# A change to a kernel

A Trainium2 kernel in raw Bass. Each change is traced through the code before it is run; then its result is given, and at the end why.

## The inputs

The reference program's inputs, by name, type and shape:

~~~text
L0_attn_hidden_states: float32 [4, 512, 128]
L0_attn_Wq: float32 [128, 128]
L0_attn_bq: float32 [128]
L0_attn_Wk: float32 [128, 128]
L0_attn_bk: float32 [128]
L0_attn_Wv: float32 [128, 128]
L0_attn_bv: float32 [128]
L0_attn_Wo: float32 [128, 128]
L0_attn_bo: float32 [128]
L0_attn_Weq: float32 [128, 128]
L0_attn_beq: float32 [128]
L0_attn_Wek: float32 [128, 128]
L0_attn_bek: float32 [128]
L0_attn_amp_w: float32 [16, 128]
L0_attn_amp_b: float32 [16]
L0_attn_ph_w: float32 [16, 128]
L0_attn_ph_b: float32 [16]
L0_attn_mix_w: float32 [16, 8, 8]
L0_attn_mix_b: float32 [16, 8]
L0_attn_ln_g: float32 [128]
L0_attn_ln_b: float32 [128]
L0_ffn_kernel: bfloat16 [128, 128]
L0_ffn_input_scale: float32 [1]
L0_ffn_kernel_scale: float32 [1]
L0_ffn_bias: bfloat16 [128]
~~~

## The kernel

This version passes the check below. Parts that the changes do not touch are left out, as marked.

~~~python
import concourse.bass as bass
from concourse import mybir
from contextlib import ExitStack
import math
fp32 = mybir.dt.float32
bf16 = mybir.dt.bfloat16
u32 = mybir.dt.uint32
ALU = mybir.AluOpType
ACT = mybir.ActivationFunctionType
B, S, D, H = 4, 512, 128, 16
HD = D // H
P = 128
NT = S // P
GH = 4
NG = H // GH
CH = 8
R = 2 * HD
TERMS = 6
KR = TERMS * R
MP = 3
SUP, DECAY, ENT, EPS = 0.3, 0.1, 0.5, 1e-5
SCALE = 1.0 / math.sqrt(HD)
NEG = -3.0e38
GROUPS = ((0, 3), (3 * R, 2), (5 * R, 1))
def attention_block(nc, hs, hsT, wqk, bqk, fac_q, fac_k, wv, wv_nat, mixbd, bv_col, mixb, wap, bap,
# ... lines 26 to 28 left out
    with ctx:
        def sb(name, shape, dt=fp32):
            return ctx.enter_context(nc.sbuf_tensor(name, shape, dt))
        def pb(name):
            return ctx.enter_context(nc.psum_tensor(name, [P, 512], fp32))
        def sem(name):
            return ctx.enter_context(nc.semaphore(name))
        hsT_sb = sb("hsT_sb", [P, B * S])
        hs_sb = sb("hs_sb", [P, B * NT, D])
# ... lines 38 to 44 left out
        bo_sb = sb("bo_sb", [P, D])
        g_sb = sb("g_sb", [P, D])
        b_sb = sb("b_sb", [P, D])
# ... lines 48 to 51 left out
        ss_sb = sb("ss_sb", [P, 1])
        fb_sb = sb("fb_sb", [P, D], bf16)
        id_sb = sb("id_sb", [P, P])
        idb_sb = sb("idb_sb", [P, P], bf16)
        fix_sb = sb("fix_sb", [P, P])
        km_sb = sb("km_sb", [P, 2])
# ... lines 58 to 63 left out
        Kst = sb("Kst", [P, NG, 2, GH, S], bf16)
        Kd = sb("Kd", [P, 2, 2, S], bf16)
# ... lines 66 to 72 left out
        PT = sb("PT", [P, 2, GH, S])
        V = sb("V", [P, B * NT, H, HD])
        Vst = sb("Vst", [P, 2, NT, GH, 32])
        CT = sb("CT", [P, NG, S])
        by_tile = lambda x: x[:, 0:NT * S].rearrange("p (t n) -> p t n", t=NT)
        on_diagonal = lambda x: x[:, :].rearrange("p (t n) -> p t n", t=NT)[:, :, 0:P]
        fixed, fixed_diag = by_tile(fixed_all), on_diagonal(fixed_all)
# ... lines 80 to 88 left out
        def lent(n):
            at[0] += n
            return early[:, at[0] - n:at[0]]
# ... lines 92 to 96 left out
        VS = [x.rearrange("p (i n) -> p i n", n=2 * D) for x in
              (Qst[:, NG - 1, :, :, :].rearrange("p f j n -> p (f j n)").bitcast(fp32),
               Rm[:, 1, :, :, :].rearrange("p j t n -> p (j t n)"))]
        HALF = B * NT // 2
        rden = sb("rden", [P, NT, H])
        x1 = sb("x1", [P, NT, D])
        x2 = sb("x2", [P, NT, D])
        st = sb("st", [P, NT, 6])
        mv = sb("mv", [P, NT, 2])
        ve = sb("ve", [P, NT])
        rstd = sb("rstd", [P, NT])
        q1 = sb("q1", [P, NT, D])
        q2 = sb("q2", [P, NT, D])
        cn = q1
        cnT = q2[:, :, :].rearrange("p t n -> p (t n)")
        xb = sb("xb", [P, NT, D], bf16)
        xq = sb("xq", [P, NT, D], bf16)
        xqT = sb("xqT", [P, S], bf16)
        SB = [pb(f"SB{i}") for i in range(3)]
        EB = pb("EB")
        ST = [pb("ST0"), pb("ST1")]
        CB = pb("CB")
        MB = pb("MB")
        VP = [CB, SB[2]]
        MBh = MB[:, :].bitcast(bf16)
        in_first = sem("in_first")
        in_rest = sem("in_rest")
        in_late = sem("in_late")
# ... lines 125 to 137 left out
        stacks_in = [sem(f"stacks_in{i}") for i in range(NG)]
        kd_ready = sem("kd_ready")
        e_ready = sem("e_ready")
        fixed_ready = sem("fixed_ready")
        s_ready = sem("s_ready")
# ... lines 143 to 152 left out
        ct_copied = sem("ct_copied")
        vp_ready = sem("vp_ready")
        vp_copied = sem("vp_copied")
        vprep = sem("vprep")
        vact = sem("vact")
        v_mixed = sem("v_mixed")
        c_pe = sem("c_pe")
        c_dve = sem("c_dve")
        c_pool = sem("c_pool")
        c_act = sem("c_act")
        k_dve = sem("k_dve")
        out_done = sem("out_done")
        passed = sem("passed")
        PE_C, DVE_C, POOL_C, ACT_C = 8, 59, 9, 2
        LAG = 6
        MAXIMA_AT = (0, 2)
        CONTEXT_AT = [(3, 0), (3, 2), (4, 0), (5, 3)]
        NORMED_AT, OUTPUT_AT, QUANTIZED_AT, FFN_AT = (6, 2), (7, 1), (13, 3), (14, 1)
        def piece(b, k):
            return 4 * b + (k - 1)
        def hold(eng, s, value):
            if isinstance(value, int):
                if value > 0:
                    eng.wait_ge(s, value)
            else:
                eng.wait_ge(s, value)
        def hold_apart(eng, s, value):
            hold(eng, s, value)
            if not isinstance(value, int):
                eng.sem_inc(passed, 1)
        block = ctx.enter_context(nc.Block())
        NFIRST, NREST, NLATE = 5, 12, 10
        LOADS = 8
        @block.sync
        def _(sp):
            def take(s, dst, src):
                sp.dma_start(dst, src).then_inc(s, 16)
# ... lines 190 to 207 left out
            def take_late():
                take(in_late, kern_sb[:, :], kern)
                take(in_late, sc_sb[:, 0:1], s_in.partition_broadcast(P))
                take(in_late, sc_sb[:, 1:2], s_k.partition_broadcast(P))
                for h_ in range(2):
                    take(in_late, hs_sb[:, h_ * 8:h_ * 8 + 8, :], hs.rearrange("(i p) d -> p i d", p=P)[:, h_ * 8:h_ * 8 + 8, :])
                take(in_late, wo_sb[:, :], wo)
                take(in_late, bo_sb[:, :], bo.partition_broadcast(P))
                take(in_late, g_sb[:, :], ln_g.partition_broadcast(P))
                take(in_late, b_sb[:, :], ln_b.partition_broadcast(P))
                take(in_late, fb_sb[:, :], fbias.partition_broadcast(P))
            def store(what, b, k, s):
                sp.dma_start(scratch[b, k % 2, k // 2].rearrange("f p r h n -> (r h) (f p) n"),
                             what.rearrange("p f a n -> p (f a) n")).then_inc(s, 16)
            def store_parts(b, k):
                hold_apart(sp, parts_ready, piece(b, k))
                store(parts[:, :, :, :], b, k, parts_stored)
# ... lines 225 to 260 left out
            def write_out(b):
                hold_apart(sp, c_dve, DVE_C * b + DVE_C)
                sp.dma_start(out[b].rearrange("(t p) d -> p t d", p=P), x1[:, :, :]).then_inc(out_done, 16)
            def body(b, first=False, last=False):
                for c in range(NG):
                    if not last:
                        store_parts(b + 1, c)
                    if not last or c == 0:
                        load_stacks(b, c + 3)
                if not first:
                    write_out(b - 1)
# ... lines 272 to 278 left out
        def _(pe):
            mm = nc.tensor.matmul
            def project(b, k, wait_sem, wait_value, bank=MB, done=proj_ready):
                hold(pe, wait_sem, wait_value)
                mm(bank[:, :], wqk_sb[:, k, :], hsT_sb[:, bass.ds(b * S, S)] if not isinstance(b, int)
                   else hsT_sb[:, b * S:b * S + S], start=True, stop=True).then_inc(done, 1)
            def entangled(b, c, j):
                g = c % NG
                if j == 0:
                    hold(pe, stacks_in[g], (LOADS * 16) * b + (LOADS * 16) * (1 + c // NG))
                hold(pe, kd_ready, 32 * b + (8 * c + 2 * j + 2))
                hold(pe, fixed_ready, 16 * b + (4 * c + j))
                for t in range(NT):
                    tile = slice(t * P, t * P + P)
                    e = mm(EB[:, tile], Qst[0:KR, g, 0, j, tile], Kd[0:KR, j % 2, 1, tile], start=True, stop=True)
                e.then_inc(e_ready, 1)
            def scores(b, c, j, t):
                g = c % NG
                tile = slice(t * P, t * P + P)
                i = 4 * j + t
                hold(pe, r_ready, 64 * b + (16 * c + (i - 2 if i else 0)))
                bank = SB[i % 3]
                s = mm(bank[:, tile], Qst[0:KR, g, 0, j, tile], Kd[0:KR, j % 2, 0, tile], start=True, stop=True)
                if t > 0:
                    s = mm(bank[:, 0:t * P], Qst[0:KR, g, 0, j, tile], Kst[0:KR, g, 0, j, 0:t * P],
                           start=True, stop=True)
                if t < NT - 1:
                    s = mm(bank[:, (t + 1) * P:S], Qst[0:KR, g, 1, j, tile],
                           Kst[0:KR, g, 1, j, (t + 1) * P:S], start=True, stop=True)
                s.then_inc(s_ready, 1)
            KM = KR + MP
            def scores_t(b, c, t, j):
                g = c % NG
                if t == 0 and j == 0:
                    hold(pe, mrows_in, 128 * b + 32 * (c + 1))
                    if isinstance(b, int) and b == c == 0:
                        pe.wait_ge(ones_set, 16 * (NG - 1))
                        pe.wait_ge(const_set, 5)
                    hold(pe, rm_ready, 16 * b + 4 * (c + 1))
                tile = slice(t * P, t * P + P)
                hold(pe, exp_ready, 64 * b + (16 * c + 4 * t + j - 1))
                bank = ST[j % 2]
                s = mm(bank[:, tile], Rm[:, c % 2, j, t, :], id_sb[:, :], start=True, stop=True, is_transpose=True)
                if t < NT - 1:
                    s = mm(bank[:, (t + 1) * P:S], Kst[0:KM, g, 0, j, tile], Qst[0:KM, g, 0, j, (t + 1) * P:S],
                           start=True, stop=True)
                if t > 0:
                    s = mm(bank[:, 0:t * P], Kst[0:KM, g, 1, j, tile], Qst[0:KM, g, 1, j, 0:t * P],
                           start=True, stop=True)
                s.then_inc(st_ready, 1)
            def contexts(b, c, t):
                if t == 0:
                    hold(pe, v_ready, 4 * b + (c + 1))
                    hold(pe, ct_copied, 4 * b + c)
                hold(pe, exp_ready, 64 * b + (16 * c + 4 * t + 4))
                for j in range(GH):
                    m = mm(CB[32 * j:32 * j + 32, :], Vst[:, c % 2, t, j, :], PT[:, t % 2, j, :],
                           start=(t == 0), stop=(t == NT - 1))
                m.then_inc(pv_ready, 1)
            def maxima_t(b, c, first):
                hold(pe, msplit, 16 * b + 4 * (c + 1))
                if first and c == 0:
                    hold(pe, early_split, 1)
                if not first and c in (1, 2):
                    hold(pe, c_dve, DVE_C * (b - 1) + (6, 9)[c - 1])
                mm(MBh[:, 0:P], mparts[:, :], idb_sb[:, :],
                   start=True, stop=True, is_transpose=True).then_inc(mt_ready, 1)
            def ending(b, slot, i):
                n = lambda x: PE_C * b + x
                after_dve = lambda x: hold(pe, c_dve, DVE_C * b + x)
                if (slot, i) in CONTEXT_AT:
                    t = CONTEXT_AT.index((slot, i))
                    if t == 0:
                        hold(pe, ct_copied, 4 * b + 4)
                    if t > 0:
                        after_dve(2 * t)
                    for g in range(NG):
                        m = mm(MB[:, g * P:g * P + P], CT[:, g, t * P:t * P + P], id_sb[:, :],
                               start=True, stop=True, is_transpose=True)
                    m.then_inc(c_pe, 1)
                if (slot, i) == NORMED_AT:
                    after_dve(8)
                    for t in range(NT):
                        m = mm(MB[:, t * P:t * P + P], cn[:, t, :], id_sb[:, :], start=True, stop=True, is_transpose=True)
                    m.then_inc(c_pe, 1)
                if (slot, i) == OUTPUT_AT:
                    hold(pe, c_act, ACT_C * b + 1)
                    for t in range(NT):
                        m = mm(MB[:, t * P:t * P + P], cnT[:, t * P:t * P + P], wo_sb[:, :], start=True, stop=True)
                    m.then_inc(c_pe, 1)
                if (slot, i) == QUANTIZED_AT:
                    after_dve(44)
                    for t in range(NT):
                        m = mm(MBh[:, t * P:t * P + P], xq[:, t, :], idb_sb[:, :], start=True, stop=True, is_transpose=True)
                    m.then_inc(c_pe, 1)
                if (slot, i) == (15, 3):
                    after_dve(45)
                if (slot, i) == FFN_AT:
                    hold(pe, c_act, ACT_C * b + 2)
                    for t in range(NT):
                        m = mm(MB[:, t * P:t * P + P], xqT[:, t * P:t * P + P], kq_sb[:, :], start=True, stop=True)
                    m.then_inc(c_pe, 1)
            pe.wait_ge(in_first, 16 * NFIRST)
            for k in range(4):
# ... lines 383 to 409 left out
            def step(b, c, t, first, last):
                for i in range(NT):
                    if not (last and c == NG - 1):
                        scores(b, c + 1, t, i)
                    n_ = 4 * (c + 1) + t + 1
                    if i == 3 and not (last and n_ >= H):
                        entangled(b, n_ // 4, n_ % 4)
                    k = 4 * t + i - LAG
                    if not (first and c == 0 and k < 0):
                        scores_t(b, c - (k < 0), k % 16 // 4, k % 4)
                    if i == 0 and not (first and c == 0 and t < 3):
                        contexts(b, c - (t < 3), (t - 3) % NT)
                    if (t, i) == MAXIMA_AT:
                        maxima_t(b, c, first)
                    if (t, i) == (1, 0) and not last:
                        project(b + 1, c, mt_copied, 4 * b + (c + 1))
                    if (t, i) == (1, 3) and not last:
                        hold(pe, proj_copied, piece(b + 1, c))
                    if not first:
                        ending(b - 1, 4 * c + t, i)
            def body(b, first=False, last=False):
                for c in range(NG):
                    for t in range(NT):
                        step(b, c, t, first, last)
# ... lines 434 to 440 left out
                scores_t(B - 1, NG - 1, k // 4, k % 4)
            contexts(B - 1, NG - 1, 2)
            contexts(B - 1, NG - 1, 3)
            for slot in range(16):
                for i in range(4):
                    ending(B - 1, slot, i)
        @block.scalar
        def _(act):
            def copy_proj(b, k, bank=MB):
                hold(act, proj_ready, piece(b, k))
                hold(act, faced_ready, piece(b, k) - 1)
                nc.scalar.activation(proj[:, :], bank[:, :], ACT.Identity, bias=bqk_sb[:, k:k + 1])\
                    .then_inc(proj_copied, 1)
            def cast_hi(b, k):
                hold(act, faced_ready, piece(b, k))
                hold(act, parts_stored, 64 * b + 16 * (k - 2))
                nc.scalar.activation(parts[:, :, 0, :], faced[:, :, :], ACT.Copy).then_inc(hi_ready, 1)
            def cast_mid(b, k):
                hold(act, left_ready, piece(b, k))
                nc.scalar.activation(parts[:, :, 1, :], faced[:, :, :], ACT.Copy).then_inc(mid_ready, 1)
            def place_maxima(b, c):
                hold(act, mt_copied, 4 * b + (c + 1))
                for f in range(2):
                    act.dma_start(Qst[KR:KR + MP, c, f, :, :].rearrange("p j n -> p (j n)"), mrows[:, :])\
                        .then_inc(mrows_in, 16)
            def exps(b, c, t, j):
                if j == 0:
                    hold(act, pv_ready, 16 * b + (4 * c + t - 1))
                hold(act, st_ready, 64 * b + (16 * c + 4 * t + j + 1))
                nc.scalar.activation(PT[:, t % 2, j, :], ST[j % 2][:, :], ACT.Exp).then_inc(exp_ready, 1)
            def copy_contexts(b, c):
                hold(act, pv_ready, 16 * b + 4 * (c + 1))
                if c == 0:
                    hold(act, c_pe, PE_C * b - 4)
                nc.scalar.activation(CT[:, c % NG, :], CB[:, :], ACT.Copy).then_inc(ct_copied, 1)
            def ending(b, slot):
                if slot == 7:
                    hold(act, c_pe, PE_C * b + 5)
                    nc.scalar.activation(cnT[:, :], MB[:, :], ACT.Copy).then_inc(c_act, 1)
                if slot == 14:
                    hold(act, c_pe, PE_C * b + 7)
                    nc.scalar.activation(xqT[:, :], MBh[:, 0:S], ACT.Copy).then_inc(c_act, 1)
            act.wait_ge(in_first, 16 * NFIRST)
            copy_proj(0, 2, SB[0])
            cast_hi(0, 2)
            copy_proj(0, 3, SB[1])
            cast_mid(0, 2)
            cast_hi(0, 3)
            cast_mid(0, 3)
            act.wait_ge(vprep, 4)
            co = lambda i: co_sb[:, i, :].rearrange("p (i h) -> p i h", h=H)
            nc.scalar.activation(co(0), ap_sb[:, :, 0:H], ACT.Exp, scale=-1.0).then_inc(vact, 1)
            nc.scalar.activation(co(1), ap_sb[:, :, H:2 * H], ACT.Tanh).then_inc(vact, 1)
            act.wait_ge(vact, 2)
            nc.scalar.activation(co_sb[:, 2, :], co_sb[:, 1, :], ACT.Sin, scale=math.pi).then_inc(vact, 1)
            act.wait_ge(const_set, 2)
            act.wait_ge(vprep, 5)
            nc.scalar.activation(co_sb[:, 3, :], co_sb[:, 3, :], ACT.Sin, scale=-math.pi, bias=halfpi[:, :])\
                .then_inc(vact, 1)
            def body(b, first=False, last=False):
                for c in range(NG):
                    for t in range(NT):
                        if not first:
                            ending(b - 1, 4 * c + t)
                        for j in range(GH):
                            k = 4 * t + j - LAG
                            if not (first and c == 0 and k < 0):
                                exps(b, c - (k < 0), k % 16 // 4, k % 4)
                            if (t, j) == (2, 1) and not (first and c == 0):
                                copy_contexts(b, c - 1)
                            if (t, j) == (0, 2):
                                place_maxima(b, c)
                            if not last and (t, j) == (1, 0):
                                copy_proj(b + 1, c)
                            if not last and (t, j) == (2, 0):
                                cast_hi(b + 1, c)
                            if not last and (t, j) == (3, 0):
                                cast_mid(b + 1, c)
# ... lines 519 to 528 left out
        def _(pool):
# ... lines 530 to 538 left out
            def split(b, k, step):
              if step == 0:
                hold(pool, proj_copied, piece(b, k))
                hold(pool, parts_ready, piece(b, k) - 1)
                both = proj[:, :].unsqueeze(1).broadcast_to([P, 2, S])
                nc.gpsimd.tensor_tensor(faced[:, :, :], both, fac_sb[k % 2][:, :, :], ALU.mult)\
                    .then_inc(faced_ready, 1)
              if step == 1:
                hold(pool, hi_ready, piece(b, k))
                nc.gpsimd.tensor_tensor(faced[:, :, :], faced[:, :, :], parts[:, :, 0, :], ALU.subtract)\
                    .then_inc(left_ready, 1)
              if step == 2:
                hold(pool, mid_ready, piece(b, k))
                nc.gpsimd.tensor_tensor(parts[:, :, 2, :], faced[:, :, :], parts[:, :, 1, :], ALU.subtract)\
                    .then_inc(parts_ready, 1)
            def less_maxima(b, c, j):
                g = c % NG
                hold(pool, r_ready, 16 * (4 * b) + (16 * c + 4 * j + 4))
                hold(pool, st_ready, 16 * (4 * b) + 16 * (c - 1))
                m = mx[:, g % 2, NT * j:NT * j + NT].unsqueeze(2).broadcast_to([P, NT, P])
                nc.gpsimd.tensor_tensor(Rm[:, g % 2, j, :, :], scored_diag[j % 2], m, ALU.subtract).then_inc(rm_ready, 1)
            def place_values(b, c):
                hold_apart(pool, pv_ready, 16 * b + 4 * (c - 1))
                if isinstance(b, int):
                    src = V[:, b * NT:b * NT + NT, c * GH:c * GH + GH, :]
                else:
                    src = V[:, bass.ds(b * NT, NT), c * GH:c * GH + GH, :]
                pool.tensor_copy(Vst[:, c % 2, :, :, 0:HD], src).then_inc(v_ready, 1)
            def ending(b, slot):
                def reciprocal_root(before, n):
                    hold_apart(pool, c_dve, DVE_C * b + before)
                    pool.tensor_scalar(ve[:, :], mv[:, :, 1], EPS, None, ALU.add).then_inc(c_pool, 1)
                    hold(pool, c_pool, POOL_C * b + n)
                    nc.gpsimd.tensor_tensor(rstd[:, :], ve[:, :], neghalf[:, :], ALU.pow).then_inc(c_pool, 1)
                rows = lambda x: x[:, :].unsqueeze(1).broadcast_to([P, NT, D])
                if slot == 8:
                    reciprocal_root(18, 1)
                if slot == 10:
                    hold(pool, c_dve, DVE_C * b + 22)
                    nc.gpsimd.tensor_tensor(x1[:, :, :], x1[:, :, :], rows(g_sb), ALU.mult).then_inc(c_pool, 1)
                    hold(pool, c_pool, POOL_C * b + 3)
                    nc.gpsimd.tensor_tensor(x1[:, :, :], x1[:, :, :], rows(b_sb), ALU.add).then_inc(c_pool, 1)
                    hold_apart(pool, c_pool, POOL_C * b + 4)
                    h_ = hs_sb[:, b * NT:b * NT + NT, :] if isinstance(b, int) else hs_sb[:, bass.ds(b * NT, NT), :]
                    nc.gpsimd.tensor_tensor(x1[:, :, :], x1[:, :, :], h_, ALU.add).then_inc(c_pool, 1)
                if slot == 11:
                    reciprocal_root(30, 6)
                if slot == 15:
                    reciprocal_root(55, 8)
            for k in (2, 3):
                for step in range(3):
                    split(0, k, step)
# ... lines 591 to 615 left out
            def body(b, first=False, last=False):
                for c in range(NG):
                    for j in range(GH):
                        if not first:
                            ending(b - 1, 4 * c + j)
                        if j == 0:
                            place_values(b, c)
                            if not last:
                                split(b + 1, c, 0)
                        if not (last and c == NG - 1):
                            less_maxima(b, c + 1, j)
                        if j in (1, 2) and not last:
                            split(b + 1, c, j)
# ... lines 629 to 635 left out
        def _(dve):
# ... lines 637 to 642 left out
            def early(ins):
                n_early[0] += 1
                ins.then_inc(early_split, 1)
                dve.wait_ge(early_split, n_early[0])
# ... lines 647 to 671 left out
            def link(ins):
                chain[0] += 1
                ins.then_inc(vprep, 1)
                dve.wait_ge(vprep, chain[0])
# ... lines 676 to 685 left out
            def klink(ins):
                kk[0] += 1
                ins.then_inc(k_dve, 1)
                dve.wait_ge(k_dve, kk[0])
            klink(v.tensor_copy(idb_sb[:, :], id_sb[:, :]))
            def quantize(dst, src, a, t1, t2, scale, step, part=(0, 9), n=None, base=0, settle=None):
                if n is not None and part[0] > 0:
                    n[0] = base + part[0]
                    settle()
                bits = lambda x: x.bitcast(u32)
                for k in range(*part):
                    if k == 0:
                        step(v.tensor_scalar(a, src, scale, None, ALU.mult))
                    if k == 1:
                        step(v.tensor_scalar(bits(t1), bits(a), 0x7F800000, None, ALU.bitwise_and))
                    if k == 2:
                        step(v.tensor_scalar(t1, t1, 2.0 ** -6, 1.5 * 2.0 ** 20, ALU.max, ALU.mult))
                    if k == 3:
                        step(v.tensor_tensor(a, a, t1, ALU.add))
                    if k == 4:
                        step(v.tensor_tensor(a, a, t1, ALU.subtract))
                    if k == 5:
                        step(v.tensor_tensor(t1, a, a, ALU.mult))
                    if k == 6:
                        step(v.tensor_scalar(t1, t1, 448.0 ** 2, 3e38, ALU.is_gt, ALU.mult))
                    if k == 7:
                        step(v.tensor_scalar(t1, t1, 3e38, 0.0, ALU.mult, ALU.mult))
                    if k == 8:
                        step(v.tensor_tensor(dst, a, t1, ALU.add))
            QUANTIZE_AT = ((0, 2), (2, 5), (5, 7), (7, 9))
            def quantize_kernel():
                dve.wait_ge(in_late, 16 * NLATE)
                klink(v.reciprocal(rs_sb[:, :], sc_sb[:, :]))
                klink(v.tensor_tensor(ss_sb[:, :], sc_sb[:, 0:1], sc_sb[:, 1:2], ALU.mult))
                quantize(kq_sb[:, :], kern_sb[:, :], q1[:, 0, :], q2[:, 0, :], None, rs_sb[:, 1:2], klink)
            def k_stacks(b, c, j):
                g = c % NG
                if j == 0:
                    hold(dve, stacks_in[g], (LOADS * 16) * b + (LOADS * 16) * (1 + c // NG))
                hold(dve, s_ready, 64 * b + (16 * c + 4 * j - 4))
                for s in range(2):
                    v.tensor_scalar(Kd[0:KR, j % 2, s, :], Kst[0:KR, g, 0, j, :], km_sb[0:KR, s:s + 1], None, ALU.mult)\
                        .then_inc(kd_ready, 1)
            def fix_diagonal(b, c, j):
                hold(dve, e_ready, 16 * b + (4 * c + j + 1))
                hold(dve, r_ready, 64 * b + (16 * c + 4 * j))
                v.tensor_tensor(fixed_diag, EB[:, :].rearrange("p (t n) -> p t n", t=NT), bc(fix_sb), ALU.mult)\
                    .then_inc(fixed_ready, 1)
            def complete(b, c, j, t):
                g = c % NG
                hold_apart(dve, s_ready, 64 * b + (16 * c + 4 * j + t + 1))
                if t == 0:
                    hold_apart(dve, fixed_ready, 16 * b + (4 * c + j + 1))
                    hold_apart(dve, rm_ready, 16 * b + (4 * c + j - 1))
                v.tensor_tensor_reduce(out=scored[j % 2][:, t, :], in0=SB[(4 * j + t) % 3][:, :], in1=fixed[:, t, :], scale=1.0,
                                       scalar=NEG, op0=ALU.add, op1=ALU.max,
                                       accum_out=mx[:, g % 2, NT * j + t:NT * j + t + 1]).then_inc(r_ready, 1)
# ... lines 743 to 756 left out
            def copy_maxima(b, c):
                hold(dve, mt_ready, 4 * b + (c + 1))
                hold(dve, mrows_in, 128 * b + 32 * c)
                v.tensor_copy(mrows[:, :], MBh[0:MP * GH * NT, 0:P]).then_inc(mt_copied, 1)
            def ending(b, slot, i):
                n = [0]
                done = lambda x: DVE_C * b + x
                def step(ins, chained=True):
                    n[0] += 1
                    ins.then_inc(c_dve, 1)
                    if chained:
                        settle()
                def settle():
                    hold_apart(dve, c_dve, done(n[0]))
                def stats(x, at):
                    n[0] = at
                    settle()
                    for t in range(NT):
                        step(v.bn_stats(st[:, t, :], x[:, t, :]), False)
                def aggregate(at):
                    n[0] = at
                    settle()
                    for t in range(NT):
                        step(v.bn_aggr(mv[:, t, :], st[:, t, :]), False)
                def normalize(dst, x, at, ready):
                    n[0] = at
                    settle()
                    hold_apart(dve, c_pool, POOL_C * b + ready)
                    for t in range(NT):
                        step(v.tensor_scalar(dst[:, t, :], x[:, t, :], mv[:, t, 0:1], rstd[:, t:t + 1],
                                             ALU.subtract, ALU.mult), False)
                product = MB[:, :].rearrange("p (t n) -> p t n", t=NT)
                here = (slot, i)
                if here in ((3, 1), (3, 3), (4, 0), (6, 0)):
                    t = ((3, 1), (3, 3), (4, 0), (6, 0)).index(here)
                    hold(dve, c_pe, PE_C * b + t + 1)
                    parts_ = MB[:, :].rearrange("p (h n) -> p h n", n=32)
                    n[0] = 2 * t
                    v.reciprocal(rden[:, t, :], parts_[:, :, HD]).then_inc(c_dve, 1)
                    n[0] += 1
                    hold(dve, c_dve, done(n[0]))
                    step(v.tensor_tensor(cn[:, t, :].rearrange("p (h d) -> p h d", d=HD), parts_[:, :, 0:HD],
                                         rden[:, t, :].unsqueeze(2).broadcast_to([P, H, HD]), ALU.mult), False)
                if here == (7, 3):
                    hold(dve, c_pe, PE_C * b + 6)
                    hold(dve, out_done, 16 * b + 16)
                    n[0] = 8
                    step(v.tensor_tensor(x1[:, :, :], product, bc(bo_sb), ALU.add))
                    h_ = hs_sb[:, b * NT:b * NT + NT, :] if isinstance(b, int) else hs_sb[:, bass.ds(b * NT, NT), :]
                    step(v.tensor_tensor(x1[:, :, :], x1[:, :, :], h_, ALU.add), False)
                if here == (8, 1):
                    stats(x1, 10)
                if here == (8, 2):
                    aggregate(14)
                if here == (9, 1):
                    normalize(x1, x1, 18, 2)
                if here == (11, 0):
                    hold_apart(dve, c_pool, POOL_C * b + 5)
                    stats(x1, 22)
                if here == (11, 1):
                    aggregate(26)
                if here == (11, 3):
                    normalize(x2, x1, 30, 7)
                if slot == 12:
                    if i == 0:
                        n[0] = 34
                        settle()
                        step(v.tensor_copy(xb[:, :, :], x2[:, :, :]))
                    quantize(xq[:, :, :], xb[:, :, :], q1[:, :, :], q2[:, :, :], None, rs_sb[:, 0:1], step,
                             QUANTIZE_AT[i], n, 35, settle)
                if here == (14, 3):
                    hold(dve, c_pe, PE_C * b + PE_C)
                    n[0] = 44
                    step(v.tensor_scalar(xb[:, :, :], product, ss_sb[:, 0:1], None, ALU.mult))
                    step(v.tensor_tensor(xb[:, :, :], xb[:, :, :], bc(fb_sb), ALU.add))
                    step(v.tensor_tensor(x2[:, :, :], x2[:, :, :], xb[:, :, :], ALU.add), False)
                if here == (15, 0):
                    stats(x2, 47)
                if here == (15, 1):
                    aggregate(51)
                if here == (15, 3):
                    normalize(x1, x2, 55, 9)
            k_stacks(0, 0, 0)
            for j in range(GH):
                fix_diagonal(0, 0, j)
# ... lines 842 to 846 left out
            def body(b, first=False, last=False):
                for c in range(NG):
                    more = not (last and c == NG - 1)
                    for j in range(GH):
                        n_ = 4 * (c + 1) + j + 1
                        if more:
                            fix_diagonal(b, c + 1, j)
                        for t in range(NT):
                            if more:
                                complete(b, c + 1, j, t)
                            if j == 0 and t == 1:
                                copy_maxima(b, c)
                            if t == 1 and not (last and n_ >= H):
                                k_stacks(b, n_ // 4, n_ % 4)
                            if not first:
                                ending(b - 1, 4 * c + j, t)
                    if more:
                        split_maxima(b, c + 1)
                    if first and c == 0:
                        quantize_kernel()
            body(0, first=True)
            with dve.Fori(1, B - 1) as b:
                body(b)
            body(B - 1, last=True)
            for slot in range(16):
                for i in range(4):
                    ending(B - 1, slot, i)
def _constants(np):
# ... lines 875 to 887 left out
def kernel(**inputs):
# ... lines 889 to 895 left out
    def chunked(x, kind):
        return x.reshape(H // CH, CH, HD, *x.shape[1:]).swapaxes(1, 2)
    def rows(plain, entangled):
        x = np.concatenate([chunked(plain, 0), chunked(entangled, 1)], axis=1)
        return x.reshape(H // CH, P, *x.shape[3:])
# ... lines 901 to 918 left out
    args = {n.removeprefix("in_"): nc.dram_tensor(n, x.shape, mybir.dt.from_np(x.dtype), kind="ExternalInput").ap()
            for n, x in arrays.items()}
    scratch = nc.dram_tensor("stacks", (B, 2, H // CH, 2, 3, R, CH, S), bf16, kind="Internal").ap()
    out = nc.dram_tensor("out", (B, S, D), fp32, kind="ExternalOutput").ap()
# ... lines 923 to 926 left out
~~~

## The check

Each version is built for the chip and then run in the instruction-level simulator with its race detector on. The run must end, and the outputs must be finite and agree with the reference within bounds. A version can fail by a data race, a semaphore race, a deadlock, NaN or inf, wrong values, a read of memory that it has not written, or a refusal by the build. The simulator fills memory that was never written with NaN and refuses most reads of bytes that still belong to an earlier tile.

## Change 1, to the kernel above

~~~diff
--- before.py
+++ after.py
@@ -73,7 +73,7 @@
         PT = sb("PT", [P, 2, GH, S])
         V = sb("V", [P, B * NT, H, HD])
         Vst = sb("Vst", [P, 2, NT, GH, 32])
-        CT = sb("CT", [P, NG, S])
+        CT = sb("CT", [P, 2, S])
         by_tile = lambda x: x[:, 0:NT * S].rearrange("p (t n) -> p t n", t=NT)
         on_diagonal = lambda x: x[:, :].rearrange("p (t n) -> p t n", t=NT)[:, :, 0:P]
         fixed, fixed_diag = by_tile(fixed_all), on_diagonal(fixed_all)
@@ -98,7 +98,10 @@
               (Qst[:, NG - 1, :, :, :].rearrange("p f j n -> p (f j n)").bitcast(fp32),
                Rm[:, 1, :, :, :].rearrange("p j t n -> p (j t n)"))]
         HALF = B * NT // 2
-        rden = sb("rden", [P, NT, H])
+        rden = sb("rden", [P, NT, GH])
+        cn = sb("cn", [P, NT, D])
+        hs_bo = sb("hs_bo", [P, NT, D])
+        hs_b = sb("hs_b", [P, NT, D])
         x1 = sb("x1", [P, NT, D])
         x2 = sb("x2", [P, NT, D])
         st = sb("st", [P, NT, 6])
@@ -107,7 +110,6 @@
         rstd = sb("rstd", [P, NT])
         q1 = sb("q1", [P, NT, D])
         q2 = sb("q2", [P, NT, D])
-        cn = q1
         cnT = q2[:, :, :].rearrange("p t n -> p (t n)")
         xb = sb("xb", [P, NT, D], bf16)
         xq = sb("xq", [P, NT, D], bf16)
@@ -156,6 +158,9 @@
         vprep = sem("vprep")
         vact = sem("vact")
         v_mixed = sem("v_mixed")
+        ctx_turned = sem("ctx_turned")
+        ctx_normed = sem("ctx_normed")
+        kd_too = sem("kd_too")
         c_pe = sem("c_pe")
         c_dve = sem("c_dve")
         c_pool = sem("c_pool")
@@ -163,11 +168,10 @@
         k_dve = sem("k_dve")
         out_done = sem("out_done")
         passed = sem("passed")
-        PE_C, DVE_C, POOL_C, ACT_C = 8, 59, 9, 2
+        PE_C, DVE_C, POOL_C, ACT_C = 4, 50, 10, 2
         LAG = 6
         MAXIMA_AT = (0, 2)
-        CONTEXT_AT = [(3, 0), (3, 2), (4, 0), (5, 3)]
-        NORMED_AT, OUTPUT_AT, QUANTIZED_AT, FFN_AT = (6, 2), (7, 1), (13, 3), (14, 1)
+        NORMED_AT, OUTPUT_AT, QUANTIZED_AT, FFN_AT = (3, 2), (6, 1), (13, 3), (14, 1)
         def piece(b, k):
             return 4 * b + (k - 1)
         def hold(eng, s, value):
@@ -286,7 +290,7 @@
                 g = c % NG
                 if j == 0:
                     hold(pe, stacks_in[g], (LOADS * 16) * b + (LOADS * 16) * (1 + c // NG))
-                hold(pe, kd_ready, 32 * b + (8 * c + 2 * j + 2))
+                hold(pe, kd_ready, 16 * b + (4 * c + j + 1))
                 hold(pe, fixed_ready, 16 * b + (4 * c + j))
                 for t in range(NT):
                     tile = slice(t * P, t * P + P)
@@ -298,6 +302,8 @@
                 i = 4 * j + t
                 hold(pe, r_ready, 64 * b + (16 * c + (i - 2 if i else 0)))
                 bank = SB[i % 3]
+                if t == 0:
+                    hold(pe, kd_too, 16 * b + (4 * c + j + 1))
                 s = mm(bank[:, tile], Qst[0:KR, g, 0, j, tile], Kd[0:KR, j % 2, 0, tile], start=True, stop=True)
                 if t > 0:
                     s = mm(bank[:, 0:t * P], Qst[0:KR, g, 0, j, tile], Kst[0:KR, g, 0, j, 0:t * P],
@@ -339,25 +345,25 @@
                 hold(pe, msplit, 16 * b + 4 * (c + 1))
                 if first and c == 0:
                     hold(pe, early_split, 1)
-                if not first and c in (1, 2):
-                    hold(pe, c_dve, DVE_C * (b - 1) + (6, 9)[c - 1])
+                if not (first and c < 2):
+                    hold(pe, ctx_normed, 8 * b + (2 * c - 2))
+                if not first and c == 1:
+                    hold(pe, c_act, ACT_C * (b - 1) + 1)
                 mm(MBh[:, 0:P], mparts[:, :], idb_sb[:, :],
                    start=True, stop=True, is_transpose=True).then_inc(mt_ready, 1)
+            def turn_contexts(b, c, last_product):
+                hold(pe, ct_copied, 4 * b + (c + 1))
+                hold(pe, c_dve, last_product)
+                hold(pe, ctx_normed, 8 * b + 2 * c)
+                for t in range(NT):
+                    m = mm(MB[:, t * P:t * P + P], CT[:, c % 2, t * P:t * P + P], id_sb[:, :],
+                           start=True, stop=True, is_transpose=True)
+                m.then_inc(ctx_turned, 1)
             def ending(b, slot, i):
                 n = lambda x: PE_C * b + x
                 after_dve = lambda x: hold(pe, c_dve, DVE_C * b + x)
-                if (slot, i) in CONTEXT_AT:
-                    t = CONTEXT_AT.index((slot, i))
-                    if t == 0:
-                        hold(pe, ct_copied, 4 * b + 4)
-                    if t > 0:
-                        after_dve(2 * t)
-                    for g in range(NG):
-                        m = mm(MB[:, g * P:g * P + P], CT[:, g, t * P:t * P + P], id_sb[:, :],
-                               start=True, stop=True, is_transpose=True)
-                    m.then_inc(c_pe, 1)
                 if (slot, i) == NORMED_AT:
-                    after_dve(8)
+                    hold(pe, ctx_normed, 8 * b + 8)
                     for t in range(NT):
                         m = mm(MB[:, t * P:t * P + P], cn[:, t, :], id_sb[:, :], start=True, stop=True, is_transpose=True)
                     m.then_inc(c_pe, 1)
@@ -367,12 +373,10 @@
                         m = mm(MB[:, t * P:t * P + P], cnT[:, t * P:t * P + P], wo_sb[:, :], start=True, stop=True)
                     m.then_inc(c_pe, 1)
                 if (slot, i) == QUANTIZED_AT:
-                    after_dve(44)
+                    after_dve(35)
                     for t in range(NT):
                         m = mm(MBh[:, t * P:t * P + P], xq[:, t, :], idb_sb[:, :], start=True, stop=True, is_transpose=True)
                     m.then_inc(c_pe, 1)
-                if (slot, i) == (15, 3):
-                    after_dve(45)
                 if (slot, i) == FFN_AT:
                     hold(pe, c_act, ACT_C * b + 2)
                     for t in range(NT):
@@ -425,6 +429,9 @@
                         project(b + 1, c, mt_copied, 4 * b + (c + 1))
                     if (t, i) == (1, 3) and not last:
                         hold(pe, proj_copied, piece(b + 1, c))
+                    if (t, i) == (3, 0) and not (first and c == 0):
+                        product = {1: 1, 3: 36}.get(c, 0)
+                        turn_contexts(b, c - 1, DVE_C * (b - 1) + product if product and not first else 0)
                     if not first:
                         ending(b - 1, 4 * c + t, i)
             def body(b, first=False, last=False):
@@ -441,6 +448,7 @@
                 scores_t(B - 1, NG - 1, k // 4, k % 4)
             contexts(B - 1, NG - 1, 2)
             contexts(B - 1, NG - 1, 3)
+            turn_contexts(B - 1, NG - 1, 0)
             for slot in range(16):
                 for i in range(4):
                     ending(B - 1, slot, i)
@@ -463,6 +471,13 @@
                 for f in range(2):
                     act.dma_start(Qst[KR:KR + MP, c, f, :, :].rearrange("p j n -> p (j n)"), mrows[:, :])\
                         .then_inc(mrows_in, 16)
+            def k_alone(b, c, j):
+                g = c % NG
+                if j == 0:
+                    hold(act, stacks_in[g], (LOADS * 16) * b + (LOADS * 16) * (1 + c // NG))
+                hold(act, s_ready, 64 * b + (16 * c + 4 * j - 4))
+                nc.scalar.activation(Kd[0:KR, j % 2, 0, :], Kst[0:KR, g, 0, j, :], ACT.Copy, scale=km_sb[0:KR, 0:1])\
+                    .then_inc(kd_too, 1)
             def exps(b, c, t, j):
                 if j == 0:
                     hold(act, pv_ready, 16 * b + (4 * c + t - 1))
@@ -470,15 +485,14 @@
                 nc.scalar.activation(PT[:, t % 2, j, :], ST[j % 2][:, :], ACT.Exp).then_inc(exp_ready, 1)
             def copy_contexts(b, c):
                 hold(act, pv_ready, 16 * b + 4 * (c + 1))
-                if c == 0:
-                    hold(act, c_pe, PE_C * b - 4)
-                nc.scalar.activation(CT[:, c % NG, :], CB[:, :], ACT.Copy).then_inc(ct_copied, 1)
+                hold(act, ctx_turned, 4 * b + (c - 1))
+                nc.scalar.activation(CT[:, c % 2, :], CB[:, :], ACT.Copy).then_inc(ct_copied, 1)
             def ending(b, slot):
-                if slot == 7:
-                    hold(act, c_pe, PE_C * b + 5)
+                if slot == 4:
+                    hold(act, c_pe, PE_C * b + 1)
                     nc.scalar.activation(cnT[:, :], MB[:, :], ACT.Copy).then_inc(c_act, 1)
                 if slot == 14:
-                    hold(act, c_pe, PE_C * b + 7)
+                    hold(act, c_pe, PE_C * b + 3)
                     nc.scalar.activation(xqT[:, :], MBh[:, 0:S], ACT.Copy).then_inc(c_act, 1)
             act.wait_ge(in_first, 16 * NFIRST)
             copy_proj(0, 2, SB[0])
@@ -487,6 +501,7 @@
             cast_mid(0, 2)
             cast_hi(0, 3)
             cast_mid(0, 3)
+            act.wait_ge(in_rest, 16 * NREST)
             act.wait_ge(vprep, 4)
             co = lambda i: co_sb[:, i, :].rearrange("p (i h) -> p i h", h=H)
             nc.scalar.activation(co(0), ap_sb[:, :, 0:H], ACT.Exp, scale=-1.0).then_inc(vact, 1)
@@ -497,6 +512,8 @@
             act.wait_ge(vprep, 5)
             nc.scalar.activation(co_sb[:, 3, :], co_sb[:, 3, :], ACT.Sin, scale=-math.pi, bias=halfpi[:, :])\
                 .then_inc(vact, 1)
+            for n_ in range(GH + 1):
+                k_alone(0, n_ // GH, n_ % GH)
             def body(b, first=False, last=False):
                 for c in range(NG):
                     for t in range(NT):
@@ -506,6 +523,9 @@
                             k = 4 * t + j - LAG
                             if not (first and c == 0 and k < 0):
                                 exps(b, c - (k < 0), k % 16 // 4, k % 4)
+                            n_ = 4 * (c + 1) + t + 1
+                            if j == 1 and not (last and n_ >= H):
+                                k_alone(b, n_ // 4, n_ % 4)
                             if (t, j) == (2, 1) and not (first and c == 0):
                                 copy_contexts(b, c - 1)
                             if (t, j) == (0, 2):
@@ -571,20 +591,24 @@
                     hold(pool, c_pool, POOL_C * b + n)
                     nc.gpsimd.tensor_tensor(rstd[:, :], ve[:, :], neghalf[:, :], ALU.pow).then_inc(c_pool, 1)
                 rows = lambda x: x[:, :].unsqueeze(1).broadcast_to([P, NT, D])
+                h_ = hs_sb[:, b * NT:b * NT + NT, :] if isinstance(b, int) else hs_sb[:, bass.ds(b * NT, NT), :]
+                if slot == 1:
+                    if isinstance(b, int):
+                        pool.wait_ge(in_late, 16 * NLATE)
+                    nc.gpsimd.tensor_tensor(hs_bo[:, :, :], h_, rows(bo_sb), ALU.add).then_inc(c_pool, 1)
+                if slot == 2:
+                    nc.gpsimd.tensor_tensor(hs_b[:, :, :], h_, rows(b_sb), ALU.add).then_inc(c_pool, 1)
                 if slot == 8:
-                    reciprocal_root(18, 1)
-                if slot == 10:
-                    hold(pool, c_dve, DVE_C * b + 22)
+                    reciprocal_root(9, 3)
+                if slot == 9:
+                    hold(pool, c_dve, DVE_C * b + 13)
                     nc.gpsimd.tensor_tensor(x1[:, :, :], x1[:, :, :], rows(g_sb), ALU.mult).then_inc(c_pool, 1)
-                    hold(pool, c_pool, POOL_C * b + 3)
-                    nc.gpsimd.tensor_tensor(x1[:, :, :], x1[:, :, :], rows(b_sb), ALU.add).then_inc(c_pool, 1)
-                    hold_apart(pool, c_pool, POOL_C * b + 4)
-                    h_ = hs_sb[:, b * NT:b * NT + NT, :] if isinstance(b, int) else hs_sb[:, bass.ds(b * NT, NT), :]
-                    nc.gpsimd.tensor_tensor(x1[:, :, :], x1[:, :, :], h_, ALU.add).then_inc(c_pool, 1)
+                    hold_apart(pool, c_pool, POOL_C * b + 5)
+                    nc.gpsimd.tensor_tensor(x1[:, :, :], x1[:, :, :], hs_b[:, :, :], ALU.add).then_inc(c_pool, 1)
                 if slot == 11:
-                    reciprocal_root(30, 6)
+                    reciprocal_root(21, 7)
                 if slot == 15:
-                    reciprocal_root(55, 8)
+                    reciprocal_root(46, 9)
             for k in (2, 3):
                 for step in range(3):
                     split(0, k, step)
@@ -712,7 +736,8 @@
                         step(v.tensor_scalar(t1, t1, 3e38, 0.0, ALU.mult, ALU.mult))
                     if k == 8:
                         step(v.tensor_tensor(dst, a, t1, ALU.add))
-            QUANTIZE_AT = ((0, 2), (2, 5), (5, 7), (7, 9))
+            QUANTIZE_AT = {(12, 0): (0, 1), (12, 1): (1, 3), (12, 2): (3, 4), (12, 3): (4, 5), (13, 0): (5, 6),
+                           (13, 1): (6, 8), (13, 2): (8, 9)}
             def quantize_kernel():
                 dve.wait_ge(in_late, 16 * NLATE)
                 klink(v.reciprocal(rs_sb[:, :], sc_sb[:, :]))
@@ -723,9 +748,8 @@
                 if j == 0:
                     hold(dve, stacks_in[g], (LOADS * 16) * b + (LOADS * 16) * (1 + c // NG))
                 hold(dve, s_ready, 64 * b + (16 * c + 4 * j - 4))
-                for s in range(2):
-                    v.tensor_scalar(Kd[0:KR, j % 2, s, :], Kst[0:KR, g, 0, j, :], km_sb[0:KR, s:s + 1], None, ALU.mult)\
-                        .then_inc(kd_ready, 1)
+                v.tensor_scalar(Kd[0:KR, j % 2, 1, :], Kst[0:KR, g, 0, j, :], km_sb[0:KR, 1:2], None, ALU.mult)\
+                    .then_inc(kd_ready, 1)
             def fix_diagonal(b, c, j):
                 hold(dve, e_ready, 16 * b + (4 * c + j + 1))
                 hold(dve, r_ready, 64 * b + (16 * c + 4 * j))
@@ -758,6 +782,15 @@
                 hold(dve, mt_ready, 4 * b + (c + 1))
                 hold(dve, mrows_in, 128 * b + 32 * c)
                 v.tensor_copy(mrows[:, :], MBh[0:MP * GH * NT, 0:P]).then_inc(mt_copied, 1)
+            def norm_contexts(b, c):
+                hold(dve, ctx_turned, 4 * b + (c + 1))
+                whole = MB[:, :].rearrange("p (t h n) -> p t h n", t=NT, n=32)
+                v.reciprocal(rden[:, :, :], whole[:, :, :, HD]).then_inc(ctx_normed, 1)
+                hold(dve, ctx_normed, 8 * b + (2 * c + 1))
+                g = c % NG
+                v.tensor_tensor(cn[:, :, g * GH * HD:(g + 1) * GH * HD].rearrange("p t (h d) -> p t h d", d=HD),
+                                whole[:, :, :, 0:HD], rden[:, :, :].unsqueeze(3).broadcast_to([P, NT, GH, HD]),
+                                ALU.mult).then_inc(ctx_normed, 1)
             def ending(b, slot, i):
                 n = [0]
                 done = lambda x: DVE_C * b + x
@@ -787,55 +820,46 @@
                                              ALU.subtract, ALU.mult), False)
                 product = MB[:, :].rearrange("p (t n) -> p t n", t=NT)
                 here = (slot, i)
-                if here in ((3, 1), (3, 3), (4, 0), (6, 0)):
-                    t = ((3, 1), (3, 3), (4, 0), (6, 0)).index(here)
-                    hold(dve, c_pe, PE_C * b + t + 1)
-                    parts_ = MB[:, :].rearrange("p (h n) -> p h n", n=32)
-                    n[0] = 2 * t
-                    v.reciprocal(rden[:, t, :], parts_[:, :, HD]).then_inc(c_dve, 1)
-                    n[0] += 1
-                    hold(dve, c_dve, done(n[0]))
-                    step(v.tensor_tensor(cn[:, t, :].rearrange("p (h d) -> p h d", d=HD), parts_[:, :, 0:HD],
-                                         rden[:, t, :].unsqueeze(2).broadcast_to([P, H, HD]), ALU.mult), False)
+                if here == (6, 3):
+                    hold(dve, c_pe, PE_C * b + 2)
+                    hold_apart(dve, c_pool, POOL_C * b + 1)
+                    hold_apart(dve, out_done, 16 * b + 16)
+                    step(v.tensor_tensor(x1[:, :, :], product, hs_bo[:, :, :], ALU.add), False)
+                if here == (7, 2):
+                    stats(x1, 1)
                 if here == (7, 3):
-                    hold(dve, c_pe, PE_C * b + 6)
-                    hold(dve, out_done, 16 * b + 16)
-                    n[0] = 8
-                    step(v.tensor_tensor(x1[:, :, :], product, bc(bo_sb), ALU.add))
-                    h_ = hs_sb[:, b * NT:b * NT + NT, :] if isinstance(b, int) else hs_sb[:, bass.ds(b * NT, NT), :]
-                    step(v.tensor_tensor(x1[:, :, :], x1[:, :, :], h_, ALU.add), False)
-                if here == (8, 1):
-                    stats(x1, 10)
+                    aggregate(5)
                 if here == (8, 2):
-                    aggregate(14)
-                if here == (9, 1):
-                    normalize(x1, x1, 18, 2)
-                if here == (11, 0):
-                    hold_apart(dve, c_pool, POOL_C * b + 5)
-                    stats(x1, 22)
-                if here == (11, 1):
-                    aggregate(26)
-                if here == (11, 3):
-                    normalize(x2, x1, 30, 7)
-                if slot == 12:
-                    if i == 0:
-                        n[0] = 34
-                        settle()
-                        step(v.tensor_copy(xb[:, :, :], x2[:, :, :]))
+                    normalize(x1, x1, 9, 4)
+                if here == (10, 2):
+                    hold_apart(dve, c_pool, POOL_C * b + 6)
+                    stats(x1, 13)
+                if here == (10, 3):
+                    aggregate(17)
+                if here == (11, 2):
+                    normalize(x2, x1, 21, 8)
+                if here == (12, 0):
+                    n[0] = 25
+                    settle()
+                    step(v.tensor_copy(xb[:, :, :], x2[:, :, :]))
+                if here in QUANTIZE_AT:
                     quantize(xq[:, :, :], xb[:, :, :], q1[:, :, :], q2[:, :, :], None, rs_sb[:, 0:1], step,
-                             QUANTIZE_AT[i], n, 35, settle)
+                             QUANTIZE_AT[here], n, 26, settle)
+                if here == (14, 2):
+                    hold(dve, c_pe, PE_C * b + PE_C)
+                    n[0] = 35
+                    step(v.tensor_scalar(xb[:, :, :], product, ss_sb[:, 0:1], None, ALU.mult), False)
                 if here == (14, 3):
-                    hold(dve, c_pe, PE_C * b + PE_C)
-                    n[0] = 44
-                    step(v.tensor_scalar(xb[:, :, :], product, ss_sb[:, 0:1], None, ALU.mult))
+                    n[0] = 36
+                    settle()
                     step(v.tensor_tensor(xb[:, :, :], xb[:, :, :], bc(fb_sb), ALU.add))
                     step(v.tensor_tensor(x2[:, :, :], x2[:, :, :], xb[:, :, :], ALU.add), False)
                 if here == (15, 0):
-                    stats(x2, 47)
+                    stats(x2, 38)
                 if here == (15, 1):
-                    aggregate(51)
+                    aggregate(42)
                 if here == (15, 3):
-                    normalize(x1, x2, 55, 9)
+                    normalize(x1, x2, 46, 10)
             k_stacks(0, 0, 0)
             for j in range(GH):
                 fix_diagonal(0, 0, j)
@@ -858,6 +882,8 @@
                                 copy_maxima(b, c)
                             if t == 1 and not (last and n_ >= H):
                                 k_stacks(b, n_ // 4, n_ % 4)
+                            if (j, t) == (3, 1) and not (first and c == 0):
+                                norm_contexts(b, c - 1)
                             if not first:
                                 ending(b - 1, 4 * c + j, t)
                     if more:
@@ -868,6 +894,7 @@
             with dve.Fori(1, B - 1) as b:
                 body(b)
             body(B - 1, last=True)
+            norm_contexts(B - 1, NG - 1)
             for slot in range(16):
                 for i in range(4):
                     ending(B - 1, slot, i)
~~~

### Trace

1. The diff, hunk by hunk.
- CT shrinks to `[P, 2, S]`; rden becomes `[P, NT, GH]`; cn, hs_bo and hs_b are new buffers, and the alias `cn = q1` goes.
- New semaphores are ctx_turned, ctx_normed, kd_too. Counts per batch become PE 4, DVE 50, Pool 10, ACT 2.
- PE: kd_ready counts halve, scores waits on kd_too, maxima_t gets new waits, turn_contexts at (3,0) replaces the four CONTEXT_AT entries, and the endings move. `after_dve(45)` at (15,3) goes.
- ACT: k_alone writes the plain half of Kd; copy_contexts uses two slots; cnT is copied at slot 4; a wait on in_rest is added.
- Pool: hs_bo and hs_b are formed at slots 1 and 2; the old adds go.
- DVE: k_stacks writes one half, norm_contexts is new, and the ending is renumbered.

2. Do the renumbered counters close? DVE: product 1, stats 5, aggregate 9, normalize 13, stats 17, aggregate 21, normalize 25, copy 26, quantize 35, scale 36, two adds 38, stats 42, aggregate 46, normalize 50. Pool: 1, 2, then 3 and 4 (root), 5 and 6 (x1), 7 and 8, 9 and 10. PE: normed 1, output 2, quantized 3, FFN 4. Waits 9, 13, 21, 46 on Pool, 4, 6, 8, 10 on DVE, and 1, 3 on ACT match. Quantize starts at base 26; part (8,9) sets n to 34 and ends at 35, which PE awaits.

3. Is CT safe with two slots? copy_contexts(b,c) writes `CT[:, c % 2]` after `ctx_turned >= 4b+c-1`, which is the count after turn c-2. For b=1, c=-1 it waits for 2, the turn of c=1. Turning c waits for ct_copied 4b+c+1. Both directions are held. CB is rewritten only after `hold(pe, ct_copied, 4 * b + c)`.

4. MB has the most users, so a middle batch is followed, with the endings belonging to b-1.
- c=0: maxima at (0,2) waits ctx_normed 8b-2; project waits mt_copied; (1,3) waits proj_copied; turn(-1) at (3,0); normed at (3,2) waits ctx_normed 8b, the end of DVE's norm(-1).
- c=1: maxima at slot 4 waits 8b and c_act 2(b-1)+1, so ACT's cnT read is over. Output at (6,1) follows proj_copied at (5,3). Turn(0) at (7,0) waits c_dve 50(b-1)+1, the x1 product.
- c=2: maxima waits 8b+2, then project and turn(1).
- c=3: maxima waits 8b+4; quantized at (13,3) follows proj_copied in the same step; FFN waits c_act 2; turn(2) at (15,0) waits 36, DVE's last MB read. That replaces the removed wait on 45.

5. Last batch: project and its proj_copied wait are absent. Does output at (6,1) overwrite maxima that DVE still copies? scores_t k=0 at (5,2) waits mrows_in 128b+32(c+1). Those DMAs are issued by ACT after mt_copied, so the DVE read is ordered first. The same line precedes turn at (3,0) and quantized at (13,3). In the tail, turn waits ctx_normed 8b+6 and normed waits 8b+8.

6. norm_contexts: the turned bank holds t*128 + 32j + n, as `(t h n)` reads it; the denominator is at n=HD=8. For c=-1, g=3 selects cn columns 96..127. Reciprocal and product are separated by ctx_normed 8b+2c+1; c=-1 gives 8b-1, which fits. rden is rewritten only after a turn that waited for the previous norm. cn is reread by PE at (3,2) and next rewritten at (7,1), after a PE count that follows it. Shapes are [P,4,4,8] with three free dimensions, one PSUM input; the Trainium skill (scalar operands and state) gives tensor_tensor three 3-D patterns.

7. Kd halves: k_alone(n) writes `Kd[0:KR, j % 2, 0, :]` after s_ready 4n-4, so scores n-2 are complete. PE awaits kd_too n+1. DVE's half keeps its e_ready ordering through fix_diagonal. Prologue n=0..4, then body n_=5 at (0,1): counts are contiguous. Kst is guarded on ACT by stacks_in. Does km_sb land first? The wait on in_rest and the vprep waits precede it; its load is in unprinted lines.

8. Could k_alone deadlock? At slot t, item 1, it needs scores of the previous slot; PE needs its result one slot later. At (3,1) it needs stack c+2, as DVE does at the same place. In the prologue it comes after vact and vprep work; part of that DVE ordering is unprinted, but link code stands before k_stacks.

9. Pool at slot 1 reads hs_sb and bo_sb, and `pool.wait_ge(in_late, ...)` runs only for an int b. In the loop, the first ending is for batch 0 with a register. Is the read unordered against the loads? body(0) on DVE runs quantize_kernel, which waits `in_late >= 160`, before complete(0,2,...). Pool's less_maxima(0,2,0) waits r_ready 36, produced after it. The loads are therefore ordered before body(1).

10. hs_bo: DVE reads after c_pool 10b+1; it is rewritten after Pool's slot-15 wait on c_dve 46. hs_b at count 2 is read after a wait on 5, which satisfies the core-to-core warning of the Trainium skill (GPSIMD engine reference); its rewrite follows the wait on 7 and later.

11. Cross-engine cycles: DVE (11,2) needs Pool slot 11, whose slot 10 needs ACT's cast_mid at (11,0), which needs PE (11,0) scores_t, which needs only DVE results before (11,2). DVE (14,2) needs PE (14,1), ACT slot 14, PE (13,3), DVE (13,2): a descending chain. DVE (6,3) needs PE (6,1) and the unchanged out_done value, whose initial increment is in unprinted lines; the passing code has that same value and SP issues write_out in the previous body.

12. cnT aliases q2: ACT writes at slot 4 after c_pe 1, which waits DVE's ctx_normed, hence after earlier quantizing; slot-12 quantizing follows c_pe 2. Space: CT -4096, rden -192, new buffers +6144, net +1856 bytes; the total cannot be formed.

13. Forecast: no printed access is left open. The riskiest new access is Pool's register-indexed read of hs_sb at slot 1, closed by r_ready in less_maxima after DVE's wait on in_late. What remains is unseen: space, views of CT, and omitted uses of the renumbered counts. A pass is expected.

Verdict before the run: it passes the check (chance of passing: 79 in 100).

### Result

The version passed the check.

## Why change 1 passed

A near version failed with a data race:

~~~text
PsumBankConflict: PSUM bank conflict (core 0): PE WRITE(MB) and the earlier DVE READ(MB) both use PSUM bank 7, partitions 0-31, and nothing orders them: the earlier instruction is DVE instruction #934 and engine PE is only synchronized with DVE instructions through #926.
Prior Instruction I-5803 : DVE TensorTensor wait:S[ctx_normed]>=29 out=[dt.float32@cn_set+64:[[512, 128], [128, 4], [1, 32]]] in=[dt.float32@MB_set:[[512, 128], [32, 16], [1, 8]], dt.float32@rden_set:[[16, 128], [1, 16], [0, 8]]] op=AluOpType.mult  update:S[ctx_normed]++1
[cut]
~~~

From that version to this one:

~~~diff
--- before.py
+++ after.py
@@ -346,4 +346,6 @@
                 if first and c == 0:
                     hold(pe, early_split, 1)
+                if not (first and c < 2):
+                    hold(pe, ctx_normed, 8 * b + (2 * c - 2))
                 if not first and c == 1:
                     hold(pe, c_act, ACT_C * (b - 1) + 1)
@@ -353,4 +355,5 @@
                 hold(pe, ct_copied, 4 * b + (c + 1))
                 hold(pe, c_dve, last_product)
+                hold(pe, ctx_normed, 8 * b + 2 * c)
                 for t in range(NT):
                     m = mm(MB[:, t * P:t * P + P], CT[:, c % 2, t * P:t * P + P], id_sb[:, :],
~~~

`MB` is one bank that seven kinds of PE write in the printed code now share: projection, maxima, turned contexts, normed, output, quantized and FFN. The easiest place to break is the tail. `turn_contexts(B - 1, NG - 1, 0)` overwrites it with no maxima, projection or FFN in between, and its `c_dve` wait is for 0.

`hold(pe, ctx_normed, 8 * b + 2 * c)` closes that. With b=3, c=3 it waits for 30, the increment of the product in `norm_contexts(3, 2)`.

The near version lacks this line. Its message names that very product: it waited for `ctx_normed` 29 = 8·3+2·2+1 and wrote `cn` from column 64 = 2·32. The message does not print the PE instruction; the tail turn is the likely one. Its remaining wait, `ct_copied` 16, counts ACT copies, which wait for `pv_ready` and for `ctx_turned` 14, neither of which proves the bank was read.

The added wait in `maxima_t` reaches at most 28, so it cannot close this pair. The rule is in the message, and the Trainium skill (PSUM) agrees: two engines on one bank and quadrant must be ordered, whatever the addresses.

On a chip. No chip run of this version is shown, and a pass in the simulator leaves that open.

The trace in hindsight. The forecast was right. Step 5 decided it with "In the tail, turn waits ctx_normed 8b+6", which is 30 for the last batch; step 4 covered the same bank inside the loop. Recounted: the DVE total of 50, the Pool total of 10, `r_ready` 36, `in_late` 160 and the net 1856 bytes all agree. Steps 7 and 8 leaned on unprinted loads and link code, step 11 on the initial `out_done` increment, and step 12 left the space total open. The pass settles these for the build and the simulator. Step 13 called the register-indexed `hs_sb` read the riskiest access; the near run shows the reuse of `MB` to be at least as fragile.

To carry over. When one PSUM bank is handed between engines in a software pipeline, check in the peeled tail too that each overwrite waits for the last reader's own increment or for one that is ordered after it (as `mrows_in` is after `mt_copied` here); a count showing that the new source data is ready does not by itself show that the bank has been read.
